# A change to a kernel

A Trainium2 kernel in raw Bass. Each change is traced through the code before it is run; then its result is given, and at the end why.

## The inputs

From the reference program:

~~~python
kernel_name = 'mk_conv_preact_d4_conv_nhwc128_r2_d8515e'
~~~

The reference program's inputs, by name, type and shape:

~~~text
x: float32 [1, 256, 256, 64]
L0_conv_Wa1: float32 [64, 16]
L0_conv_ba1: float32 [16]
L0_conv_Wa2: float32 [64, 16]
L0_conv_ba2: float32 [16]
L0_conv_Wb1: float32 [64, 16]
L0_conv_bb1: float32 [16]
L0_conv_Wb2: float32 [64, 16]
L0_conv_bb2: float32 [16]
L0_conv_ln2_g: float32 [16]
L0_conv_ln2_b: float32 [16]
L0_conv_Wg: float32 [64, 64]
L0_conv_bg: float32 [64]
L0_conv_Wz: float32 [16, 64]
L0_conv_bz: float32 [64]
L1_conv_mask: float32 [1, 256, 256]
L1_conv_pi_w: float32 [64, 64]
L1_conv_gi_w: float32 [64, 64]
L1_conv_pi_b: float32 [64]
L1_conv_gi_b: float32 [64]
L1_conv_po_w: float32 [64, 32]
L1_conv_go_w: float32 [64, 32]
L1_conv_po_b: float32 [64]
L1_conv_go_b: float32 [64]
L1_conv_ni_w: float32 [64]
L1_conv_ni_b: float32 [64]
L1_conv_no_w: float32 [32]
L1_conv_no_b: float32 [32]
L2_conv_norm_in_w: float32 [64]
L2_conv_norm_in_b: float32 [64]
L2_conv_g_in_w: float32 [128, 64]
L2_conv_p_in_w: float32 [128, 64]
L2_conv_g_out_w: float32 [64, 64]
L2_conv_norm_out_w: float32 [64]
L2_conv_norm_out_b: float32 [64]
L2_conv_p_out_w: float32 [64, 64]
L3_conv_src_mask: float32 [1, 256]
L3_conv_norm_scale: float32 [64]
L3_conv_norm_bias: float32 [64]
L3_conv_W_left: float32 [64, 64]
L3_conv_b_left: float32 [64]
L3_conv_W_right: float32 [64, 64]
L3_conv_b_right: float32 [64]
L3_conv_W_lgate: float32 [64, 64]
L3_conv_b_lgate: float32 [64]
L3_conv_W_rgate: float32 [64, 64]
L3_conv_b_rgate: float32 [64]
L3_conv_W_ogate: float32 [64, 64]
L3_conv_b_ogate: float32 [64]
L3_conv_out_norm_scale: float32 [64]
L3_conv_out_norm_bias: float32 [64]
L3_conv_W_out: float32 [64, 64]
L3_conv_b_out: float32 [64]
~~~

## The kernel

This version passes the check below. Parts that the changes do not touch are left out, as marked.

~~~python
from contextlib import ExitStack
import numpy as np
import concourse.bass as bass
# ... lines 4 to 10 stand in the diff
P = 128
N = 256
C = 64
HALF = N * N // 2
T = 512
NT = HALF // T
# ... lines 17 to 24 stand in the diff
def constants():
    k = np.zeros((P, K_ALL), np.float32)
    row = np.arange(P)
    k[:, K_ID:K_ID + P] = np.eye(P)
    for at, n in ((K_C64, 64), (K_C32, 32), (K_C16, 16)):
# ... lines 30 to 35 stand in the diff
        for j in range(JP if nq == 1 else tiles):
            for part in range(3):
                for q in range(nq):
                    for h in range(2):
                        col = K_SEL + (at + j) * P + q * 2 * cz + h * cz
                        if nq == 1:
# ... lines 42 to 46 left out
def known(eng, value):
    return value if isinstance(value, int) else eng.snap(value)
def at_least(eng, sem, value):
    if not isinstance(value, int) or value > 0:
        eng.wait_ge(sem, value)
class Steps:
    def __init__(self, sem):
        self.sem, self.n = sem, 0
    def done(self, instruction):
        instruction.then_inc(self.sem, 1)
        self.n += 1
    def wait(self, eng):
        at_least(eng, self.sem, self.n)
# ... lines 60 to 63 left out
WEIGHTS = RAW + ["zc"]
SLOT = {name: n for n, name in enumerate(WEIGHTS)}
# ... lines 66 to 79 left out
BIAS = {name: n for n, (name, _, _) in enumerate(FOLDED)}
PROJECTIONS = {1: ["gi", "pi"], 2: ["g2", "p2"], 3: ["g3", "p3"]}
OUTPUT_GATE = {2: "go2", 3: "go3"}
STACKED = ["g2", "p2", "g3", "p3"]
class Core:
    def __init__(self, nc, ctx, ins, out):
        self.nc, self.ins, self.out = nc, ins, out
        self.spent = []
        def sb(name, shape, dt=F32):
            return ctx.enter_context(nc.sbuf_tensor(name, shape, dt))
        self.xT = sb("xT", [P, HALF])
        self.w = sb("w", [P, len(WEIGHTS), P])
# ... lines 92 to 108 stand in the diff
        self.gate_d = nc.dram_tensor("gate_rows", (P, PITCH), F32).ap()
        self.rstd_d = nc.dram_tensor("rstd_parts", (3, 2 * HALF), BF16).ap()
    def area(self, shape, at, dt=F32):
        n = int(np.prod(shape))
        words = n if dt == F32 else (n + 1) // 2
        ap = self.work[:, at:at + words]
        if dt != F32:
            ap = ap.bitcast(dt)
        if len(shape) == 2:
            ap = ap.rearrange("p (a b) -> p a b", a=shape[0])
        if len(shape) == 3:
            ap = ap.rearrange("p (a b c) -> p a b c", a=shape[0], b=shape[1])
        assert at + words <= self.work.shape[1], (shape, at)
        return ap, at + words
    def sems(self, phase, names):
        if not self.spent or self.spent[-1][0] != phase:
            if len(self.spent) >= 2:
                for s in self.spent[-2][1]:
                    self.nc.gpsimd.sem_clear(s)
            if len(self.spent) >= 3:
                for s in self.spent[-3][1]:
                    self.nc.release_semaphore(s)
            self.spent.append((phase, []))
        found = [self.nc.alloc_semaphore(f"{phase}_{n}") for n in names.split()]
        self.spent[-1][1].extend(found)
        return found
# ... lines 135 to 150 left out
        for name, raw, at in (("g2", "g_in_w", 0), ("p2", "p_in_w", 0), ("go2", "g_out_w", h * C),
                              ("pout", "p_out_w", h * C)):
            put(name, h * C, at, ins[f"L2_conv_{raw}"].T)
        for name, raw, at in (("g3", "lgate", 0), ("g3", "rgate", C), ("p3", "left", 0), ("p3", "right", C),
                              ("go3", "ogate", h * C), ("wout", "out", h * C)):
            put(name, h * C, at, ins[f"L3_conv_W_{raw}"])
    return w
def vector_layout(ins):
# ... lines 159 to 163 left out
    layer = {**dict.fromkeys(VECTORS[1:5], "L0"), **dict.fromkeys(VECTORS[5:13], "L1"),
             **dict.fromkeys(VECTORS[13:17], "L2"), **dict.fromkeys(VECTORS[17:], "L3")}
    for name, l in layer.items():
        sides = {"b_gates": ("b_lgate", "b_rgate"), "b_values": ("b_left", "b_right")}.get(name, (name,))
        raw = np.concatenate([ins[f"{l}_conv_{side}"] for side in sides])
        v[:, VEC[name]] = np.tile(raw, P // raw.shape[0])
    return v
def load_weights(core):
    nc, ins, bank = core.nc, core.ins, core.bank
    consts, at = core.area([K_ALL], 0)
    zc_t, at = core.area([P], at)
    w = lambda name: core.w[:, SLOT[name], :]
    col = lambda name: core.vec[:, VEC[name]:VEC[name] + 1]
    def columns(names, first=0, last=None):
        at = SLOT[names[0]]
        return core.w[:, at + first:at + (last or len(names)), :].rearrange("p n m -> p (n m)")
    cuts = [(n, a, min(a + 4, len(f[0]))) for n, f in enumerate(FOLDS) for a in range(0, len(f[0]), 4)]
    with ExitStack() as ctx:
        landed, placed, zc_made, bias_mm, bias_sb, turned, scaled, centred, kept = core.sems(
# ... lines 183 to 185 left out
        def _(sp):
            sp.dma_start(core.w[:, 0:len(RAW), :], ins["weights"]).then_inc(landed, 16)
            sp.dma_start(core.vec[:, :], ins["vectors"]).then_inc(landed, 16)
        @block.tensor
        def _(pe):
            pe.wait_ge(landed, 48)
            for n, (name, _, shift) in enumerate(FOLDED):
                rows = slice(0, C if name in STACKED else P)
                mm = pe.matmul(bank[0][:, n:n + 1], w(name)[rows, :], col(shift)[rows, :], start=True, stop=True)
            mm.then_inc(bias_mm, 1)
            pe.wait_ge(zc_made, 1)
            pe.transpose(bank[1][:, 0:P], zc_t, consts[:, K_ID:K_ID + P]).then_inc(turned, 1)
            for n, (f, first, last) in enumerate(cuts):
# ... lines 199 to 201 left out
                pe.matmul(bank[2 + n % 4][:, 0:(last - first) * P], consts[:, centre:centre + P],
                          columns(names, first, last), start=True, stop=True).then_inc(centred, 1)
        @block.vector
        def _(dve):
            dve.wait_ge(landed, 48)
            dve.tensor_scalar(zc_t, consts[:, K_C64:K_C64 + P], col("out_norm_scale"), None,
                              ALU.mult).then_inc(zc_made, 1)
            dve.wait_ge(bias_mm, 1)
            for names, _, scale, _, _ in FOLDS:
                dve.tensor_scalar(columns(names), columns(names), col(scale), None, ALU.mult).then_inc(scaled, 1)
            for n, (name, b, _) in enumerate(FOLDED):
                if b:
                    ins_ = dve.tensor_tensor(core.bias[:, n:n + 1], bank[0][:, n:n + 1], col(b), ALU.add)
                else:
                    ins_ = dve.tensor_copy(core.bias[:, n:n + 1], bank[0][:, n:n + 1])
                ins_.then_inc(bias_sb, 1)
            dve.wait_ge(turned, 1)
            dve.tensor_copy(w("zc"), bank[1][:, 0:P]).then_inc(placed, 1)
            dve.tensor_copy(core.sel[:, :, :].rearrange("p a b -> p (a b)"), consts[:, K_SEL:K_ALL]).then_inc(placed, 1)
        @block.scalar
        def _(act):
# ... lines 223 to 229 stand in the diff
                nc.scalar.copy(columns(FOLDS[f][0], first, last), bank[2 + n % 4][:, 0:(last - first) * P]
                               ).then_inc(kept, 1)
def enter(core):
    nc, bank = core.nc, core.bank
    KC = 8
    x = core.ins["x"].rearrange("a (h p) (n k) c -> (a n) p h k c", h=2, k=KC)
    loads = N // KC
    xin, at = core.area([4, 2 * KC * C], 0)
    xpix, at = core.area([4, KC * 2 * C], at)
    xT = core.xT[:, :].rearrange("q (p k) -> q p k", k=N)
    with ExitStack() as ctx:
        paired_v, paired_a, turned, kept, counted = core.sems("enter", "paired_v paired_a turned kept counted")
        landed = core.sems("enter", "in0 in1 in2 in3")
# ... lines 243 to 249 left out
        def pairs(i, b):
            return (paired_v, paired_a)[b % 2], 2 * i + b // 2 + 1
        def pair(eng, copy, i, b):
            eng.wait_ge(landed[b], 32 * i + 32)
            at_least(eng, turned, 8 * i + 2 * b - 6)
            copy(xpix[:, b, :].rearrange("p (k h c) -> p h k c", k=KC, h=2),
                 xin[:, b, :].rearrange("p (h k c) -> p h k c", k=KC, h=2)).then_inc(pairs(i, b)[0], 1)
# ... lines 257 to 261 left out
        def _(sp):
            def load(i, b):
                n_at = known(sp, 4 * i + b)
                if not isinstance(i, int):
                    sem, value = pairs(i, b)
# ... lines 267 to 273 left out
        def _(pe):
            def turn(i, b):
                sem, value = pairs(i, b)
                pe.wait_ge(sem, value)
                for half in range(2):
                    at_least(pe, kept, 8 * i + 2 * b + half - 7)
                    for k in range(4):
                        at = (4 * half + k) * P
                        mm = pe.transpose(bank[2 * b + half][:, k * P:(k + 1) * P], xpix[:, b, at:at + P],
# ... lines 283 to 317 left out
def fold_group_norm(core, layer):
    nc, bank = core.nc, core.bank
    f = core.fold
    mean_var, gmean, dev, spread, gvar, r, b = (f[:, 0:2], f[:, 2:3], f[:, 3:4], f[:, 4:5], f[:, 5:6], f[:, 6:7], f[:, 7:8])
    b12, bg, ub = f[:, 8:9], f[:, 9:10], f[:, 10:11]
    w = lambda name: core.w[:, SLOT[name], :]
    with ExitStack() as ctx:
        dve_s, pe_s, pow_s = core.sems(f"fold{layer}", "dve pe pow")
        block = ctx.enter_context(nc.Block())
        @block.vector
        def _(dve):
            step = Steps(dve_s)
# ... lines 330 to 332 left out
            step.wait(dve)
            step.done(dve.tensor_tensor(dev, mean_var[:, 0:1], gmean, ALU.subtract))
            step.wait(dve)
            step.done(dve.scalar_tensor_tensor(out=spread, in0=dev, scalar=dev, in1=mean_var[:, 1:2],
                                               op0=ALU.mult, op1=ALU.add))
            dve.wait_ge(pe_s, 2)
            step.done(dve.tensor_scalar(gvar, bank[1][:, 0:1], core.cols[:, 0:1], None, ALU.add))
            dve.wait_ge(pow_s, 1)
            step.done(dve.scalar_tensor_tensor(out=b, in0=gmean, scalar=-1.0, in1=r, op0=ALU.mult, op1=ALU.mult))
            if layer == 0:
                dve.wait_ge(pe_s, 4)
                step.done(dve.tensor_scalar(w("w12"), w("w12"), r, None, ALU.mult))
                step.done(dve.tensor_scalar(w("wg"), w("wg"), r, None, ALU.mult))
                step.done(dve.tensor_tensor(b12, bank[2][:, 0:1], core.vec[:, VEC["b12"]:VEC["b12"] + 1], ALU.add))
                step.done(dve.tensor_tensor(bg, bank[3][:, 0:1], core.vec[:, VEC["bg"]:VEC["bg"] + 1], ALU.add))
            else:
# ... lines 349 to 363 stand in the diff
            pool.wait_ge(dve_s, 5)
            pool.tensor_tensor(r, gvar, core.cols[:, 2:3], ALU.pow).then_inc(pow_s, 1)
        @block.tensor
        def _(pe):
            pe.wait_ge(dve_s, 1)
            pe.matmul(bank[0][:, 0:1], core.grp[:, :], mean_var[:, 0:1], start=True, stop=True).then_inc(pe_s, 1)
# ... lines 370 to 378 left out
def project0(core, b12):
    nc, bank, xT = core.nc, core.bank, core.xT
    first, at = core.area([4, T], 0)
    prod, at = core.area([4, T], at)
    hid, at = core.area([4, T], at)
    wst = core.w[:, SLOT["w12"], :]
    dst = core.hid_d[0:64, 0:HALF].rearrange("q (n s t) -> n q s t", s=8, t=T)
# ... lines 386 to 391 left out
    with ExitStack() as ctx:
        mm, one, two, act_s = core.sems("proj0", "mm one two act")
        stored = core.sems("proj0", "st0 st1 st2 st3")
        block = ctx.enter_context(nc.Block())
        @block.tensor
        def _(pe):
            def pair(p, b):
                for k in range(2):
                    t = 2 * p + k
                    at_least(pe, two, t - 3)
                    pe.matmul(bank[2 * (b % 2) + k][:, :], wst, xT[:, ds(t * T, T)], start=True,
                              stop=True).then_inc(mm, 1)
            each_pair(pe.Fori, pair)
        @block.scalar
        def _(act):
            def factors(p, b):
                for k in range(2):
                    t, f = 2 * p + k, 2 * (b % 2) + k
                    act.wait_ge(mm, t + 1)
                    at_least(act, two, t - 3)
                    nc.scalar.activation(first[0:64, f, :], bank[f][0:64, :], ACT.Identity,
                                         bias=b12[0:64, :]).then_inc(one, 1)
            def sigmoid(p, b):
                act.wait_ge(two, 2 * p + 2)
                at_least(act, stored[b], 8 * (p - b))
                nc.scalar.activation(hid[:, b, :], prod[:, b, :], ACT.Sigmoid).then_inc(act_s, 1)
            def pair(p, b):
                factors(p, b)
                if not (isinstance(p, int) and p == 0):
                    sigmoid(p - 1, (b - 1) % 4)
# ... lines 422 to 424 left out
        def _(dve):
            def pair(p, b):
                for k in range(2):
                    f = 2 * (b % 2) + k
                    dve.wait_ge(one, 2 * p + k + 1)
                    at_least(dve, act_s, p - 3)
                    dve.scalar_tensor_tensor(out=prod[64 * k:64 * k + 64, b, :], in0=bank[f][64:128, :],
                                             scalar=b12[64:128, :], in1=first[0:64, f, :], op0=ALU.add,
                                             op1=ALU.mult).then_inc(two, 1)
            each_pair(dve.Fori, pair)
        @block.sync
        def _(sp):
            with sp.Fori(0, NT // 8) as i:
                for b in range(4):
                    i_at = known(sp, i)
                    sp.wait_ge(act_s, 4 * i + b + 1)
                    for k in range(2):
                        sp.dma_start(dst[ds(i_at, 1), :, 2 * b + k, :].rearrange("a q t -> q (a t)"),
# ... lines 443 to 680 stand in the diff
        landed, rep, made = core.sems(f"mask{layer}", "landed rep made")
        block = ctx.enter_context(nc.Block())
        if layer == 1:
            @block.sync
            def _(sp):
                sp.dma_start(mask, core.ins["L1_conv_mask"].rearrange("a (h p) k -> p (a h) k", h=2)).then_inc(landed, 16)
            @block.tensor
            def _(pe):
                pe.wait_ge(landed, 16)
                for kk in range(2):
                    for r in range(2):
                        mm = pe.transpose(core.bank[0][:, kk * N + r * P:kk * N + r * P + P],
                                          mask[:, r, kk * P:kk * P + P], core.ident[:, :])
                mm.then_inc(rep, 1)
            @block.vector
            def _(dve):
                dve.wait_ge(rep, 1)
                dve.tensor_copy(mask_t, core.bank[0][:, :]).then_inc(made, 1)
                dve.wait_ge(made, 1)
            return
        m = core.ins["L3_conv_src_mask"]
        m2, at = core.area([P], 6000)
        m1, at = core.area([N], at)
        ones, at = core.area([P], at)
# ... lines 705 to 710 left out
        def _(pe):
            pe.wait_ge(landed, 32)
            pe.transpose(core.bank[0][:, 0:2], m2[0:2, :], core.ident[0:2, 0:2]).then_inc(rep, 1)
            pe.wait_ge(made, 1)
            pe.matmul(core.bank[1][:, 0:N], ones[0:1, :], m1[0:1, :], start=True, stop=True).then_inc(rep, 1)
        @block.vector
        def _(dve):
            dve.memset(ones[0:1, :], 1.0).then_inc(made, 1)
            dve.wait_ge(rep, 1)
            dve.tensor_copy(mcol, core.bank[0][:, 0:2]).then_inc(made, 1)
            dve.wait_ge(rep, 2)
            dve.wait_ge(made, 2)
            dve.tensor_tensor(msq, mcol, mcol, ALU.mult).then_inc(made, 1)
# ... lines 724 to 726 left out
def mix(core, layer, part, channels, rows, offsets, turns, z_row, cz, mask, mask_t, sums):
    nc, bank = core.nc, core.bank
    s1, s2 = sums
    shift, msq = core.fold[:, 11:12], core.fold[:, 8:10]
    at = 4 * 2 * N
    ab, at = core.area([8, 2 * N], at)
    tt, at = core.area([4, 2 * N], at)
    zs, at = core.area([2, 2 * N], at)
    sq, at = core.area([2, 2 * N], at)
    src = [r.rearrange("(h m) (p k) -> m p h k", h=2, k=N) for r in rows]
# ... lines 737 to 739 left out
    TB = [[bank[0], bank[1]], [bank[2], bank[3]]]
    ZB = [bank[4], bank[5]]
    with ExitStack() as ctx:
        (masked_a, masked_b, turn_mm, ta_sb, tb_sb, z_mm, z_sb, sq_sb, s1_sb, s2_sb, begun, shifted) = core.sems(
            f"mix{layer}{part}", "masked_a masked_b turn_mm ta_sb tb_sb z_mm z_sb sq_sb s1_sb s2_sb begun shifted")
        landed = core.sems(f"mix{layer}{part}", "in0 in1 in2 in3")
        stored = core.sems(f"mix{layer}{part}", "st0 st1")
# ... lines 747 to 756 left out
        def exists(c):
            return not isinstance(c, int) or 0 <= c < channels
# ... lines 759 to 902 left out
    at = 4 * 2 * N
    root, at = core.area([2 * N], at)
    var, at = core.area([2 * N], at)
    rec, at = core.area([2 * N], at)
    parts, at = core.area([3, 2 * N], at, BF16)
    eps = core.cols[:, 1:2] if layer == 3 else core.cols[:, 0:1]
    flat_mask = mask.rearrange("p h k -> p (h k)")
    with ExitStack() as ctx:
        dve_s, ready, rooted, split, stored = core.sems(f"var{layer}", "dve ready rooted split stored")
# ... lines 912 to 947 left out
def finish(core, layer, nq, bg):
    nc, bank, xT = core.nc, core.bank, core.xT
    cz = C // nq
    J = SETS[nq]
    sets = NT // nq
    groups = sets // J
    out_w = {0: [f"wz{q}" for q in range(4)], 1: ["po0", "po1"], 2: ["pout"], 3: ["wout"]}[layer]
    stored_gate = layer >= 2
    FAC, GB, OB = [bank[0], bank[1]], [bank[2], bank[3]], bank[4:8]
    z, at = core.area([2, J, T], 0)
    gate, at = core.area([2, J, T] if stored_gate else [4, T], at)
    parts, at = core.area([2, T], at, BF16)
    zn, at = core.area([2, T], at)
    TERMS = 2 if stored_gate else 4
    term, at = core.area([TERMS, T], at)
    w = lambda name: core.w[:, SLOT[name], :]
    bias = lambda name: core.bias[:, BIAS[name]:BIAS[name] + 1]
# ... lines 965 to 985 left out
        at = j * nq + q - n
# ... lines 987 to 997 left out
    with ExitStack() as ctx:
        fac_mm, zn_sb, gate_mm, gate_sb, out_mm, term_sb, x_sb, stat_sb, cen_mm, cen_sb, zeroed = core.sems(
            f"fin{layer}", "fac_mm zn_sb gate_mm gate_sb out_mm term_sb x_sb stat_sb cen_mm cen_sb zeroed")
# ... lines 1001 to 1033 left out
            def factor(g, e, j):
                if j == 0:
                    pe.wait_ge(landed[e], 8 * z_loads * (g - e) + 16 * z_loads)
                at_least(pe, zn_sb, g * J + j - 1)
                pe.matmul(FAC[j % 2][:, :], core.sel[:, SEL[nq] + j, :], parts[:, e, :], start=True,
                          stop=True).then_inc(fac_mm, 1)
# ... lines 1040 to 1102 left out
        def _(dve):
            def statistics(g, j, q):
                t = number(g, j, q)
                dve.wait_ge(x_sb, t + 1)
                dve.bn_stats(core.stats[:, ds(t, 1), :].rearrange("p a s -> p (a s)"),
                             xT[:, columns(g, j, q)]).then_inc(stat_sb, 1)
            def normed(g, e, j):
                s = g * J + j
                if j == 0:
                    dve.wait_ge(landed[e], 8 * z_loads * (g - e) + 16 * z_loads)
                dve.wait_ge(fac_mm, s + 1)
                at_least(dve, out_mm if layer < 3 else cen_mm, nq * (s - 1))
                dve.tensor_tensor(zn[:, j % 2, :], FAC[j % 2][:, :], z[:, e, j, :], ALU.mult).then_inc(zn_sb, 1)
# ... lines 1116 to 1132 left out
            def one_set(g, e, j):
# ... lines 1134 to 1136 left out
                if layer == 3:
                    gated(g, e, j)
                    before = earlier(g, j, 0, 2)
# ... lines 1140 to 1142 left out
                for q in range(nq):
# ... lines 1144 to 1149 left out
                    before = earlier(g, j, q, 2)
# ... lines 1151 to 1161 left out
def leave(core):
    nc, bank = core.nc, core.bank
    KC = 8
    dst = core.out.rearrange("a (h p) (n k) c -> (a n) p h k c", h=2, k=KC)
    stores = N // KC
    res, at = core.area([4, 2 * KC * C], 0)
    xT = core.xT[:, :].rearrange("q (p k) -> q p k", k=N)
# ... lines 1169 to 1174 left out
    with ExitStack() as ctx:
        turned, kept_a, kept_v = core.sems("leave", "turned kept_a kept_v")
        stored = core.sems("leave", "st0 st1 st2 st3")
# ... lines 1178 to 1180 left out
        def _(pe):
            for n in range(stores):
                for half in range(2):
                    at_least(pe, kept[half], n - 3)
                    for k in range(4):
                        mm = pe.transpose(bank[2 * (n % 4) + half][:, k * P:(k + 1) * P],
                                          xT[:, :, n * KC + 4 * half + k], core.ident[:, :])
                    mm.then_inc(turned, 1)
        def keep(half, eng, copy):
            def one(n, b):
                eng.wait_ge(turned, 2 * n + half + 1)
# ... lines 1192 to 1203 left out
        def _(sp):
            with sp.Fori(0, stores // 4) as i:
                for b in range(4):
# ... lines 1207 to 1209 left out
                    for h in range(2):
                        sp.dma_start(dst[ds(at, 1), :, h, :, :].rearrange("a p k c -> p (a k c)"),
                                     res[:, b, h * KC * C:(h + 1) * KC * C]).then_inc(stored[b], 16)
            for s in stored:
                sp.wait_ge(s, 8 * stores)
def build(nc, ins, out):
    with ExitStack() as ctx:
        core = Core(nc, ctx, ins, out)
        sums = [core.area([2 * N], n * 2 * N)[0] for n in range(2)]
        mask, at = core.area([2, N], 2 * 2 * N)
        mask_t, _ = core.area([2 * N], at)
        rows = lambda first, n: core.hid_d[first:first + n, 0:HALF]
        load_weights(core)
        enter(core)
        b12, bg, _, _ = fold_group_norm(core, 0)
        project0(core, b12)
        mix(core, 0, 0, 16, (rows(0, 64), rows(0, 64)), (0, 16), (True, False), 0, 16, None, None, sums)
# ... lines 1227 to 1245 stand in the diff
        finish(core, 3, 1, None)
        leave(core)
def kernel(**inputs):
    import concourse.bacc as bacc
    from concourse.bass_utils import run_bass_kernel_spmd
    nc = bacc.Bacc("TRN2", target_bir_lowering=False, num_devices=1)
# ... lines 1252 to 1254 left out
    for name, a in {**used, "weights": weight_layout(inputs), "vectors": vector_layout(inputs),
# ... lines 1256 to 1258 left out
        ins[name] = nc.dram_tensor(f"in_{name}", a.shape, mybir.dt.from_np(a.dtype), kind="ExternalInput").ap()
# ... lines 1260 to 1263 left out
~~~

## The check

Each version is built for the chip and then run in the instruction-level simulator with its race detector on. The run must end, and the outputs must be finite and agree with the reference within bounds. A version can fail by a data race, a semaphore race, a deadlock, NaN or inf, wrong values, a read of memory that it has not written, or a refusal by the build. The simulator fills memory that was never written with NaN and refuses most reads of bytes that still belong to an earlier tile.

## Change 1, to the kernel above

~~~diff
--- before.py
+++ after.py
@@ -4,7 +4,6 @@
 from concourse import mybir
 F32 = mybir.dt.float32
 BF16 = mybir.dt.bfloat16
-F32R = mybir.dt.float32r
 ALU = mybir.AluOpType
 ACT = mybir.ActivationFunctionType
 ds = bass.ds
@@ -17,8 +16,10 @@
 JP = 16
 SETS = {1: 4, 2: 4, 4: 2}
 PITCH = HALF + 1024
-K_ID, K_C64, K_C32, K_C16, K_GRP, K_SUM, K_EPS5, K_EPS6, K_POW, K_SEL = (
-    0, 128, 256, 384, 512, 640, 702, 703, 704, 705)
+WIN = 2 * (JP - 1) + 32
+K_ID, K_C64, K_C32, K_C16, K_GRP, K_SUM = 0, 128, 256, 384, 512, 640
+K_EPS5 = K_SUM + 2 * WIN
+K_EPS6, K_POW, K_SEL = K_EPS5 + 1, K_EPS5 + 2, K_EPS5 + 3
 NSEL = JP + SETS[2] + SETS[4]
 K_ALL = K_SEL + NSEL * P
 SEL = {1: 0, 2: JP, 4: JP + SETS[2]}
@@ -30,6 +31,7 @@
         k[:, at:at + P] = np.eye(P) - (row[:, None] // n == row[None] // n) / n
     k[:, K_GRP:K_GRP + P] = (row[:, None] % C // 2 == row[None] % C // 2) / 4
     k[row, K_SUM + 2 * (JP - 1) + row // C] = 1 / C
+    k[row, K_SUM + WIN + 2 * (JP - 1) + 1 - row // C] = 1 / C
     k[:, K_EPS5], k[:, K_EPS6], k[:, K_POW] = 1e-5, 1e-6, -0.5
     for nq, at in SEL.items():
         cz, tiles = C // nq, SETS[nq]
@@ -92,17 +94,14 @@
         self.ident = sb("ident", [P, P])
         self.c64 = sb("c64", [P, P])
         self.grp = sb("grp", [P, P])
-        self.summer = sb("summer", [P, 2 * (JP - 1) + 32], F32R)
+        self.summer = sb("summer", [P, 2 * WIN])
         self.cols = sb("cols", [P, 3])
         self.sel = sb("sel", [P, NSEL, P], BF16)
         self.vec = sb("vec", [P, len(VECTORS)])
         self.bias = sb("bias", [P, len(FOLDED)])
         self.stats = sb("stats", [P, NT, 6])
         self.fold = sb("fold", [P, 16])
-        self.w_hi = sb("w_hi", [P, 2, P], F32R)
-        self.w_lo = sb("w_lo", [P, 2, P], F32R)
-        self.x_parts = sb("x_parts", [P, 4, 2, T], F32R)
-        self.work = sb("work", [P, 10752])
+        self.work = sb("work", [P, 15296])
         self.bank = [ctx.enter_context(nc.psum_tensor(f"bank{n}", [P, T], F32)) for n in range(8)]
         self.hid_d = nc.dram_tensor("hidden_rows", (2 * P, PITCH), F32).ap()
         self.z_d = nc.dram_tensor("z_rows", (P, PITCH), F32).ap()
@@ -223,7 +222,7 @@
             act.dma_start(consts, ins["constants"]).then_inc(landed, 16)
             act.wait_ge(landed, 48)
             for dst, at, n in ((core.ident, K_ID, P), (core.c64, K_C64, P), (core.grp, K_GRP, P),
-                               (core.summer, K_SUM, 2 * (JP - 1) + 32), (core.cols, K_EPS5, 3)):
+                               (core.summer, K_SUM, 2 * WIN), (core.cols, K_EPS5, 3)):
                 nc.scalar.copy(dst[:, :], consts[:, at:at + n]).then_inc(placed, 1)
             for n, (f, first, last) in enumerate(cuts):
                 act.wait_ge(centred, n + 1)
@@ -349,15 +348,7 @@
                 step.done(dve.tensor_scalar(w("center"), core.c64[:, :], r, None, ALU.mult))
                 dve.wait_ge(pe_s, 3)
                 step.done(dve.tensor_copy(ub, bank[2][:, 0:1]))
-                names = PROJECTIONS[layer]
-                raw = core.w[:, SLOT[names[0]]:SLOT[names[0]] + len(names), :]
-                hi, lo = core.w_hi[:, 0:len(names), :], core.w_lo[:, 0:len(names), :]
-                step.done(dve.tensor_scalar(hi, raw, r, None, ALU.mult))
-                step.wait(dve)
-                step.done(dve.scalar_tensor_tensor(out=lo, in0=raw, scalar=r, in1=hi.bitcast(F32), op0=ALU.mult,
-                                                   op1=ALU.subtract))
-                if layer in OUTPUT_GATE:
-                    name = OUTPUT_GATE[layer]
+                for name in PROJECTIONS[layer] + ([OUTPUT_GATE[layer]] if layer in OUTPUT_GATE else []):
                     step.done(dve.tensor_scalar(w(name), w(name), r, None, ALU.mult))
         @block.gpsimd
         def _(pool):
@@ -443,238 +434,241 @@
                                      hid[64 * k:64 * k + 64, b, :]).then_inc(stored[b], 16)
             for s in stored:
                 sp.wait_ge(s, 32 * (NT // 8))
-def project(core, layer, gates, values, ub, gmean):
+def project(core, layer, gate_w, value_w, ogate_w, ub, gmean):
     nc, bank, xT = core.nc, core.bank, core.xT
-    stacked = layer >= 2
-    NG, NV = len(gates), len(values)
-    LAG = 3
-    SPLIT = 9
-    U, STAT, VB = bank[0:2], bank[2], bank[6:8]
+    stacked = ogate_w is not None
+    NV = 2 if stacked else 1
+    NG = 3 if stacked else 1
+    STEP = 2 * NG
+    H = 8
+    LEAD = 3
+    U, STAT = [bank[0], bank[1], bank[4], bank[5]], [bank[2], bank[6]]
     FAC = [bank[3], bank[2]]
-    GB = [bank[4], bank[5], bank[0], bank[1]]
-    h, at = core.area([4, T], 0)
+    GB = [bank[4], bank[5], bank[0], bank[1]] if stacked else [bank[4], bank[5]]
+    VB = bank[6:8] if stacked else [bank[6], bank[7], bank[0], bank[1]]
+    h, at = core.area([H, T], 0)
     sq = h
-    rows, at = core.area([T], at)
-    rec, rest, sd = (rows[32 * n:32 * n + 32, :] for n in range(3))
-    three, at = core.area([T], at, BF16)
-    parts, at = core.area([NT // JP, T], at, BF16)
+    sd, at = core.area([T], at)
+    rec, at = core.area([T], at)
+    rest, at = core.area([T], at)
+    three, at = core.area([3, T], at, BF16)
+    parts, at = core.area([2, NT // JP, T], at, BF16)
     res, at = core.area([4, NG * T], at)
-    x_parts = core.x_parts
     groups = NT // JP
-    eps = core.cols[0:32, 1:2] if layer == 3 else core.cols[0:32, 0:1]
+    eps = core.cols[:, 1:2] if layer == 3 else core.cols[:, 0:1]
     w = lambda name: core.w[:, SLOT[name], :]
-    rows_of = [slice(0, C), slice(C, 2 * C)] if stacked else [slice(0, P)]
     bias = lambda name: core.bias[:, BIAS[name]:BIAS[name] + 1]
-    w_part = {name: (core.w_hi[:, n, :], core.w_lo[:, n, :]) for n, name in enumerate(PROJECTIONS[layer])}
-    gate_of = [NG - NV + v for v in range(NV)]
+    lower, upper = slice(0, C), slice(C, 2 * C)
     result = lambda j, m: res[:, j % 4, m * T:m * T + T]
-    group_parts = lambda g: parts[:, ds(g, 1), :].rearrange("p a t -> p (a t)")
-    dsts = ([core.gate_d, core.hid_d[0:P, :], core.hid_d[P:2 * P, :]] if stacked else [core.hid_d[0:P, :]])
-    def statistics(loop, body):
-        for g in range(2):
-            for j in range(JP):
-                body(g, j)
-        with loop(2, groups) as g:
-            for j in range(JP):
-                body(g, j)
-    def projections(loop, body):
-        for j in range(JP):
+    stores = (NG, NG + 1)
+    def pairs(loop, body):
+        for j in range(0, JP, 2):
             body(0, j)
         with loop(1, groups - 1) as g:
-            for j in range(JP):
+            for j in range(0, JP, 2):
                 body(g, j)
-        for j in range(JP):
+        for j in range(0, JP, 2):
             body(groups - 1, j)
-    def within(t, n=NT):
-        return not isinstance(t, int) or t < n
+    def exists(t):
+        return not isinstance(t, int) or t < NT
     with ExitStack() as ctx:
-        (u_mm, sq_sb, sq_hi_sb, sq_lo_sb, sum_mm, sd_sb, split_s, fac_mm, h_sb, hi_sb, lo_sb, gate_mm, val_mm,
-         gate_sb, val_sb, zeroed) = core.sems(f"proj{layer}", "u_mm sq_sb sq_hi_sb sq_lo_sb sum_mm sd_sb split fac_mm "
-                                              "h_sb hi_sb lo_sb gate_mm val_mm gate_sb val_sb zeroed")
+        (u_mm, sq_sb, sum_mm, sd_sb, rec_sb, split, fac_mm, h_sb, gate_mm, val_mm, gate_sb, val_sb, zeroed) = core.sems(
+            f"proj{layer}", "u_mm sq_sb sum_mm sd_sb rec_sb split fac_mm h_sb gate_mm val_mm gate_sb val_sb zeroed")
+        parts_in = core.sems(f"proj{layer}", "parts0 parts1")
         stored = core.sems(f"proj{layer}", "st0 st1 st2 st3")
         block = ctx.enter_context(nc.Block())
-        def buffer_free(eng, t):
-            if isinstance(t, int) and t < 4:
-                eng.wait_ge(sum_mm, NT - 3 + t)
-            else:
-                eng.wait_ge(val_mm, NV * (t - 3))
-        def high(act, t, j):
-            act.wait_ge(h_sb, t + 1)
-            buffer_free(act, t)
-            nc.scalar.copy(x_parts[:, j % 4, 0, :], h[:, j % 4, :]).then_inc(hi_sb, 1)
         @block.tensor
         def _(pe):
-            def mean_square(t, g, j):
-                pe.wait_ge(sq_lo_sb, t + 1)
-                if j == 0:
-                    at_least(pe, sd_sb, g)
-                window = core.summer[:, 2 * (JP - 1 - j):2 * (JP - 1 - j) + 32]
-                pe.matmul(STAT[0:32, :], window, x_parts[:, j % 4, 0, :], start=(j == 0), stop=False)
-                pe.matmul(STAT[0:32, :], window, x_parts[:, j % 4, 1, :], start=False,
-                          stop=(j == JP - 1)).then_inc(sum_mm, 1)
-            def statistic(g, j):
+            def two_tiles(outs, weights, movings, made):
+                for out, x, first, second in ((outs[0], movings[0], lower, upper), (outs[1], movings[1], upper, lower)):
+                    pe.matmul(out[first, :], weights[lower, lower], x[lower, :], start=True, stop=True)
+                    pe.matmul(out[second, :], weights[upper, upper], x[upper, :], start=True,
+                              stop=True).then_inc(made, 1)
+            def centered(s):
+                for k in range(2):
+                    at_least(pe, sq_sb, 4 * (s - 1) + 2 * k + 2)
+                    columns = [(JP * (2 * k + n) + s) * T for n in range(2)]
+                    two_tiles(U[2 * k:2 * k + 2], w("center"), [xT[:, at:at + T] for at in columns], u_mm)
+            def mean_squares(s):
+                pe.wait_ge(sq_sb, 4 * s + 4)
+                for q in range(4):
+                    window = WIN * (q % 2) + 2 * (JP - 1 - s)
+                    mm = pe.matmul(STAT[s // 8][32 * q:32 * q + 32, :], core.summer[:, window:window + 32],
+                                   sq[:, 4 * (s % 2) + q, :], start=(s % 8 == 0), stop=(s % 8 == 7))
+                mm.then_inc(sum_mm, 1)
+            def factor(t, g, j):
+                if t in (0, JP // 2):
+                    pe.wait_ge(parts_in[t // (JP // 2)], 16 * 12)
+                if t == 1:
+                    pe.wait_ge(sd_sb, 1)
+                at_least(pe, h_sb, t - 1)
+                pe.matmul(FAC[j % 2][:, :], core.sel[:, SEL[1] + j, :],
+                          parts[:, j // (JP // 2), g, :], start=True, stop=True).then_inc(fac_mm, 1)
+            def ahead(g, j):
                 t = g * JP + j
-                at_least(pe, sq_sb, t - 1)
-                pe.matmul(U[j % 2][:, :], w("center"), xT[:, ds(t * T, T)], start=True, stop=True).then_inc(u_mm, 1)
-                if j >= LAG:
-                    mean_square(t - LAG, g, j - LAG)
-                elif not (isinstance(g, int) and g == 0):
-                    mean_square(t - LAG, g - 1, j - LAG + JP)
-            def factor(t, g, j):
-                if j == 0:
-                    pe.wait_ge(split_s, SPLIT * (g + 1))
-                if isinstance(t, int) and t == 1:
-                    pe.wait_ge(sd_sb, groups)
-                at_least(pe, h_sb, t - 1)
-                pe.matmul(FAC[j % 2][:, :], core.sel[:, SEL[1] + j, :], group_parts(g), start=True,
-                          stop=True).then_inc(fac_mm, 1)
-            def products(outs, name, j, rows, made):
-                w_hi, w_lo = w_part[name]
-                hi, lo = x_parts[:, j % 4, 0, :], x_parts[:, j % 4, 1, :]
-                terms = ((w_hi, hi), (w_lo, hi), (w_hi, lo))
-                for k, (weights, moving) in enumerate(terms):
-                    for out, r in zip(outs, rows):
-                        mm = pe.matmul(out, weights[r, :], moving[r, :], start=(k == 0), stop=(k == 2))
-                        if k == 2:
-                            mm.then_inc(made, 1)
-            def projection(g, j):
+                if t < NT:
+                    factor(t, t // JP, t % JP)
+            def both_halves(outs, name, j, made):
+                for out, r in zip(outs, (lower, upper)):
+                    pe.matmul(out[:, :], w(name)[r, :], h[r, j % H, :], start=True, stop=True).then_inc(made, 1)
+            def gate_banks(n):
+                return [GB[n % 4], GB[(n + 1) % 4]]
+            def pair(g, j):
                 t = g * JP + j
-                if j < JP - 3:
-                    factor(t + 3, g, j + 3)
-                elif within(g + 1, groups):
-                    factor(t + 3, g + 1, j + 3 - JP)
-                pe.wait_ge(lo_sb, t + 1)
-                bank_of = lambda m: GB[(NG * j + m) % 4][:, :]
-                if stacked:
-                    at_least(pe, gate_sb, NG * t - 3)
-                    pe.matmul(bank_of(0), w(gates[0]), h[:, j % 4, :], start=True, stop=True).then_inc(gate_mm, 1)
-                at_least(pe, gate_sb, NG * t + NG - 4)
-                products([bank_of(m) for m in gate_of], gates[-1], j, rows_of, gate_mm)
-                at_least(pe, val_sb, NV * t if stacked else t - 1)
-                products([VB[(NV * j + v) % 2][:, :] for v in range(NV)], values[0], j, rows_of, val_mm)
-            statistics(pe.Fori, statistic)
+                first = t == 0
+                for n in range(2):
+                    ahead(g, j + LEAD + n)
+                if first:
+                    pe.wait_ge(sq_sb, NT)
+                if not stacked:
+                    pe.wait_ge(h_sb, t + 2)
+                    two = [h[:, j % H, :], h[:, j % H + 1, :]]
+                    at_least(pe, gate_sb, t)
+                    two_tiles(GB, w(gate_w), two, gate_mm)
+                    at_least(pe, val_sb, t - 2)
+                    if first:
+                        pe.wait_ge(sd_sb, 2)
+                    two_tiles([VB[j % 4], VB[j % 4 + 1]], w(value_w), two, val_mm)
+                    return
+                n = 3 * t
+                k = 3 * j
+                pe.wait_ge(h_sb, t + 1)
+                at_least(pe, gate_sb, n - 2)
+                both_halves(gate_banks(k), gate_w, j, gate_mm)
+                at_least(pe, val_sb, 2 * t)
+                if first:
+                    pe.wait_ge(sd_sb, 2)
+                both_halves(VB, value_w, j, val_mm)
+                pe.wait_ge(h_sb, t + 2)
+                at_least(pe, gate_sb, n)
+                two_tiles(gate_banks(k + 2), w(ogate_w), [h[:, j % H, :], h[:, j % H + 1, :]], gate_mm)
+                at_least(pe, gate_sb, n + 2)
+                both_halves(gate_banks(k + 4), gate_w, j + 1, gate_mm)
+                at_least(pe, val_sb, 2 * t + 2)
+                both_halves(VB, value_w, j + 1, val_mm)
+            for s in range(JP):
+                centered(s)
+                if s:
+                    mean_squares(s - 1)
             factor(0, 0, 0)
-            for t in range(NT - LAG, NT):
-                mean_square(t, groups - 1, t % JP)
             factor(1, 0, 1)
+            mean_squares(JP - 1)
             factor(2, 0, 2)
-            projections(pe.Fori, projection)
+            for u in range(NT // 2):
+                pair(2 * u // JP, 2 * u % JP)
         @block.scalar
         def _(act):
-            def high_square(t, j):
-                act.wait_ge(sq_sb, t + 1)
-                at_least(act, sum_mm, t - 3)
-                nc.scalar.copy(x_parts[:, j % 4, 0, :], sq[:, j % 4, :]).then_inc(sq_hi_sb, 1)
-            def root(g):
-                act.wait_ge(sum_mm, JP * g + JP)
-                at_least(act, split_s, SPLIT * (g - 1) + 4)
-                nc.scalar.activation(sd, STAT[0:32, :], ACT.Sqrt, bias=eps).then_inc(sd_sb, 1)
-            def statistic(g, j):
+            def squares(s):
+                at_least(act, sum_mm, s - 1)
+                for q in range(4):
+                    act.wait_ge(u_mm, 4 * s + q + 1)
+                    nc.scalar.activation(sq[:, 4 * (s % 2) + q, :], U[q][:, :], ACT.Square, bias=ub).then_inc(sq_sb, 1)
+            def root(x):
+                act.wait_ge(sum_mm, 8 * (x + 1))
+                at_least(act, rec_sb, x)
+                nc.scalar.activation(sd, STAT[x][:, :], ACT.Sqrt, bias=eps).then_inc(sd_sb, 1)
+            def pair(g, j):
                 t = g * JP + j
-                behind = not (isinstance(g, int) and g == 0)
-                if j == LAG and behind:
-                    root(g - 1)
-                act.wait_ge(u_mm, t + 1)
-                at_least(act, sq_lo_sb, t - 3)
-                nc.scalar.activation(sq[:, j % 4, :], U[j % 2][:, :], ACT.Square, bias=ub).then_inc(sq_sb, 1)
-                if j or behind:
-                    high_square(t - 1, j - 1)
-            def projection(g, j):
-                t = g * JP + j
-                if within(t + 2):
-                    high(act, t + 2, j + 2)
-                for m in range(NG):
-                    act.wait_ge(gate_mm, NG * t + m + 1)
-                    if m == 0:
-                        at_least(act, stored[j % 4], 16 * NG * (JP // 4 * g + j // 4))
-                    nc.scalar.activation(result(j, m), GB[(NG * j + m) % 4][:, :],
-                                         ACT.Sigmoid, bias=bias(gates[m])).then_inc(gate_sb, 1)
-            statistics(act.Fori, statistic)
-            high_square(NT - 1, NT - 1)
-            high(act, 0, 0)
-            root(groups - 1)
-            high(act, 1, 1)
-            projections(act.Fori, projection)
+                before = lambda n: 16 * stores[n] * (JP // 4 * g + j // 4)
+                def sigmoid(n, name, tile, column):
+                    act.wait_ge(gate_mm, NG * t + n + 1)
+                    nc.scalar.activation(result(tile, column), GB[(NG * j + n) % len(GB)][:, :], ACT.Sigmoid,
+                                         bias=bias(name)).then_inc(gate_sb, 1)
+                at_least(act, stored[j % 4], before(0))
+                if not stacked:
+                    sigmoid(0, gate_w, j, 0)
+                    at_least(act, stored[j % 4 + 1], before(1))
+                    sigmoid(1, gate_w, j + 1, 0)
+                    return
+                sigmoid(0, gate_w, j, 1)
+                sigmoid(1, gate_w, j, 2)
+                sigmoid(2, ogate_w, j, 0)
+                at_least(act, stored[j % 4 + 1], before(1))
+                sigmoid(3, ogate_w, j + 1, 0)
+                sigmoid(4, gate_w, j + 1, 1)
+                sigmoid(5, gate_w, j + 1, 2)
+            for s in range(JP):
+                squares(s)
+                if s == 9:
+                    root(0)
+            root(1)
+            pairs(act.Fori, pair)
         @block.gpsimd
         def _(pool):
-            def low(t, j):
-                pool.wait_ge(hi_sb, t + 1)
-                buffer_free(pool, t)
-                pool.tensor_tensor(x_parts[:, j % 4, 1, :], h[:, j % 4, :], x_parts[:, j % 4, 0, :].bitcast(F32),
-                                   ALU.subtract).then_inc(lo_sb, 1)
-            def projection(g, j):
-                if within(g * JP + j + 2):
-                    low(g * JP + j + 2, j + 2)
-            low(0, 0)
-            low(1, 1)
-            projections(pool.Fori, projection)
+            a, b, c = (three[:, n, :] for n in range(3))
+            for x in range(2):
+                pool.wait_ge(rec_sb, x + 1)
+                if x:
+                    pool.wait_ge(parts_in[0], 16 * 12)
+                pool.tensor_copy(a, rec).then_inc(split, 1)
+                pool.wait_ge(split, 4 * x + 1)
+                pool.tensor_tensor(rest, rec, a, ALU.subtract).then_inc(split, 1)
+                pool.wait_ge(split, 4 * x + 2)
+                pool.tensor_copy(b, rest).then_inc(split, 1)
+                pool.wait_ge(split, 4 * x + 3)
+                pool.tensor_tensor(c, rest, b, ALU.subtract).then_inc(split, 1)
         @block.vector
         def _(dve):
-            def split(g, step):
-                a, b, c = (three[32 * n:32 * n + 32, :] for n in range(3))
-                if step < 4:
-                    if step == 0:
-                        dve.wait_ge(sd_sb, g + 1)
-                    k = slice(step * T // 4, (step + 1) * T // 4)
-                    dve.reciprocal(rec[:, k], sd[:, k]).then_inc(split_s, 1)
-                    return
-                dve.wait_ge(split_s, SPLIT * g + step)
-                if step == 4:
-                    dve.tensor_copy(a, rec).then_inc(split_s, 1)
-                if step == 5:
-                    dve.tensor_tensor(rest, rec, a, ALU.subtract).then_inc(split_s, 1)
-                if step == 6:
-                    dve.tensor_copy(b, rest).then_inc(split_s, 1)
-                if step == 7:
-                    dve.tensor_tensor(c, rest, b, ALU.subtract).then_inc(split_s, 1)
-                if step == 8:
-                    dve.tensor_copy(group_parts(g)[0:96, :], three[0:96, :]).then_inc(split_s, 1)
-            def statistic(g, j):
-                t = g * JP + j
-                dve.wait_ge(sq_hi_sb, t + 1)
-                at_least(dve, sum_mm, t - 3)
-                dve.tensor_tensor(x_parts[:, j % 4, 1, :], sq[:, j % 4, :], x_parts[:, j % 4, 0, :].bitcast(F32),
-                                  ALU.subtract).then_inc(sq_lo_sb, 1)
-                if LAG < j <= LAG + SPLIT and not (isinstance(g, int) and g == 0):
-                    split(g - 1, j - LAG - 1)
+            def inverse(x):
+                dve.wait_ge(sd_sb, x + 1)
+                at_least(dve, split, 4 * x)
+                dve.reciprocal(rec, sd).then_inc(rec_sb, 1)
             def normed(t, j):
                 dve.wait_ge(fac_mm, t + 1)
-                if isinstance(t, int) and t < 4:
-                    dve.wait_ge(sum_mm, NT - 3 + t)
-                elif stacked:
-                    dve.wait_ge(gate_mm, NG * (t - 3))
-                else:
-                    dve.wait_ge(lo_sb, t - 3)
-                dve.scalar_tensor_tensor(out=h[:, j % 4, :], in0=xT[:, ds(t * T, T)], scalar=gmean,
+                if isinstance(t, int) and t < LEAD:
+                    dve.wait_ge(sum_mm, JP - 1)
+                if isinstance(t, int) and t == LEAD:
+                    dve.wait_ge(sum_mm, JP)
+                dve.scalar_tensor_tensor(out=h[:, j % H, :], in0=xT[:, ds(t * T, T)], scalar=gmean,
                                          in1=FAC[j % 2][:, :], op0=ALU.subtract, op1=ALU.mult).then_inc(h_sb, 1)
-            def projection(g, j):
+            def tile(g, j):
                 t = g * JP + j
-                if within(t + 3):
-                    normed(t + 3, j + 3)
-                if isinstance(g, int) and g == 0 and j < SPLIT:
-                    split(groups - 1, j)
+                if exists(t + LEAD):
+                    normed(t + LEAD, j + LEAD)
                 for m in range(NV):
                     dve.wait_ge(val_mm, NV * t + m + 1)
-                    dve.wait_ge(gate_sb, NG * t + gate_of[m] + 1)
-                    r = result(j, gate_of[m])
-                    dve.scalar_tensor_tensor(out=r, in0=VB[(NV * j + m) % 2][:, :], scalar=bias(values[m]),
+                    n = NG * (t - j % 2) + (4 * (j % 2) + m if stacked else j % 2)
+                    dve.wait_ge(gate_sb, n + 1)
+                    r = result(j, m + 1 if stacked else 0)
+                    dve.scalar_tensor_tensor(out=r, in0=VB[(NV * j + m) % len(VB)][:, :], scalar=bias(value_w),
                                              in1=r, op0=ALU.add, op1=ALU.mult).then_inc(val_sb, 1)
+            def pair(g, j):
+                tile(g, j)
+                tile(g, j + 1)
             dve.memset(parts, 0.0).then_inc(zeroed, 1)
-            dve.wait_ge(zeroed, 1)
-            statistics(dve.Fori, statistic)
-            for t in range(3):
+            inverse(0)
+            for t in range(LEAD):
                 normed(t, t)
-            projections(dve.Fori, projection)
+            inverse(1)
+            pairs(dve.Fori, pair)
         @block.sync
         def _(sp):
+            sp.wait_ge(zeroed, 1)
+            for x in range(2):
+                for n, step in enumerate((1, 3, 4)):
+                    sp.wait_ge(split, 4 * x + step)
+                    for q in range(4):
+                        sp.dma_start(parts[32 * n + 16 * x:32 * n + 16 * x + 16, x, q, :],
+                                     three[32 * q + 16 * x:32 * q + 16 * x + 16, n, :]).then_inc(parts_in[x], 16)
             with sp.Fori(0, NT // 4) as i:
                 for k in range(4):
                     at = known(sp, (4 * i + k) * T)
+                    def swapped(dst, src):
+                        if k % 2 == 0:
+                            sp.dma_start(dst[:, ds(at, T)], src).then_inc(stored[k], 16)
+                            return
+                        sp.dma_start(dst[lower, ds(at, T)], src[upper, :]).then_inc(stored[k], 16)
+                        sp.dma_start(dst[upper, ds(at, T)], src[lower, :]).then_inc(stored[k], 16)
                     sp.wait_ge(val_sb, i * (4 * NV) + NV * (k + 1))
-                    for m in range(NG):
-                        sp.dma_start(dsts[m][:, ds(at, T)], result(k, m)).then_inc(stored[k], 16)
-            for s in stored:
-                sp.wait_ge(s, 16 * NG * (NT // 4))
+                    if not stacked:
+                        swapped(core.hid_d[0:P, :], result(k, 0))
+                        continue
+                    for m in range(2):
+                        sp.dma_start(core.hid_d[m * P:m * P + P, ds(at, T)], result(k, m + 1)).then_inc(stored[k], 16)
+                    sp.wait_ge(gate_sb, i * (2 * STEP) + STEP * (k // 2) + 3)
+                    swapped(core.gate_d, result(k, 0))
+            for k, s in enumerate(stored):
+                sp.wait_ge(s, 16 * stores[k % 2] * (NT // 4))
 def make_mask(core, layer, mask, mask_t):
     nc = core.nc
     with ExitStack() as ctx:
@@ -1227,19 +1221,19 @@
         fold_sums(core, 0, 16, mask, sums)
         finish(core, 0, 4, bg)
         _, _, ub, gmean = fold_group_norm(core, 1)
-        project(core, 1, ["gi"], ["pi"], ub, gmean)
+        project(core, 1, "gi", "pi", None, ub, gmean)
         make_mask(core, 1, mask, mask_t)
         mix(core, 1, 0, 16, (rows(0, P), rows(0, P)), (0, 16), (True, True), 0, 32, mask, mask_t, sums)
         mix(core, 1, 1, 16, (rows(0, P), rows(0, P)), (32, 48), (False, False), 16, 32, mask, mask_t, sums)
         fold_sums(core, 1, 32, mask, sums)
         finish(core, 1, 2, None)
         _, _, ub, gmean = fold_group_norm(core, 2)
-        project(core, 2, ["go2", "g2", "g2"], ["p2", "p2"], ub, gmean)
+        project(core, 2, "g2", "p2", "go2", ub, gmean)
         mix(core, 2, 0, 64, (rows(0, 2 * P), rows(0, 2 * P)), (0, C), (True, True), 0, 64, None, None, sums)
         fold_sums(core, 2, 64, mask, sums)
         finish(core, 2, 1, None)
         _, _, ub, gmean = fold_group_norm(core, 3)
-        project(core, 3, ["go3", "g3", "g3"], ["p3", "p3"], ub, gmean)
+        project(core, 3, "g3", "p3", "go3", ub, gmean)
         make_mask(core, 3, mask, mask_t)
         mix(core, 3, 0, 64, (rows(0, 2 * P), rows(0, 2 * P)), (0, C), (False, False), 0, 64, mask, mask_t, sums)
         fold_sums(core, 3, 64, mask, sums)
~~~

### Trace

1. The hunks in order.
- `F32R` is dropped. `WIN`=62, `K_EPS5`=764, `K_SEL`=767 and `K_ALL`=3583, with a second summing window in `constants()`.
- `Core`: `summer` becomes [P,124] F32; `w_hi`, `w_lo` and `x_parts` go; `work` grows from 10752 to 15296 words.
- `load_weights`: the copy into `summer` is widened.
- `fold_group_norm`: projection weights are scaled by `r` in place.
- `project`: rewritten. All eight banks, `h` (8 slots), `sd`, `rec`, `rest`, `three`, `parts`, `res`, 13 named semaphores plus `parts_in` and `stored`.
- `build`: new arguments for `project`.

2. Space. The removed or replaced tensors took 16384 (`x_parts`) + 2048 (`w_hi`, `w_lo`) + 248 (`summer`) + 43008 (`work`) = 61688 bytes. The new `work` and `summer` take 61184 + 496 = 61680. The rest is unchanged, so SBUF use does not grow. Inside `work`, stacked: h 4096, three row buffers 1536, `three` 768, `parts` 2048, `res` 6144, total 14592 ≤ 15296. `load_weights` needs 3583+128. Both fit the assert in `area`.

3. Constants. For an even quarter q the window starts at 30-2s, so the nonzero column 30+row//64 becomes 2s+half. For odd q the start is 62+30-2s and the column 62+31-row//64 becomes 2s+1-half. `two_tiles` puts the lower input half into the upper output half for its second tile, which is U[1] or U[3], hence odd q. The reversed window restores the order. `summer` is fully copied from the constants, zeros included.

4. Legality of `two_tiles`. It uses row tile 0 to column tile 0 and row tile 64 to column tile 64 in one bank, then the crossed pair in the other bank. Can the two row tiles collide in a bank? The Trainium skill's PSUM page quotes AWS that different row tiles may not access one bank together, but the measured error there is for one bank × quadrant, and here the halves are different quadrants. `start=True` clears only the written quadrants, so the halves do not disturb each other. A residual doubt stays about how strictly the simulator reads the AWS sentence. Weight blocks: centring subtracts within 64-blocks (`row//n`), and `go2`, `go3` are placed at `h*C, h*C`. The layout of `gi` and `pi` is left out; the two halves are different image rows, which implies block-diagonal weights.

5. Statistics, first trips. `centered(0)` waits for nothing and fills banks 0,1,4,5, with `u_mm` 1..4 raised after each bank's second half. The TensorE page states that matmuls complete in program order, so one increment covers both halves. `squares(0)` waits `4*s+q+1`. `centered(1)` waits `sq_sb` 2, then 4, so each bank pair has been read. `mean_squares(0)` waits 4. `squares(2)` reuses slots 0..3 and waits `sum_mm` 1, which is `mean_squares(0)`. At s=15 it waits 14, which is the count after s=13. The slots close.

6. `STAT`. s=0..7 accumulate in bank 2 and s=8..15 in bank 6, each quadrant with its own start. Rows not selected receive zero, so the root sees eps and stays finite. `root(0)` follows `squares(9)` and needs `sum_mm` 8; PE reaches `mean_squares(7)` after `centered(8)`, which needs only `squares(7)`. No cycle. `root(1)` needs `sum_mm` 16 and `rec_sb` 1.

7. Splitting. DVE `inverse(0)` waits `sd_sb` 1. Pool writes a, rest, b, c with `split` 1..4, waiting on itself between steps, as the GPSIMD page's warning about consecutive Pool instructions requires. SP waits 1, 3, 4, exactly the counts of a, b, c. Twelve DMAs give `parts_in` 192. For x=1 Pool waits `parts_in[0]` 192 before overwriting `three`, and `inverse(1)` waits `split` 4 before overwriting `rec`. Who writes rows 96..127 of `parts`, which PE reads? The memset does, and SP waits `zeroed` before its DMAs. Row 32n+16x+i, slot x, quarter q comes from tile 16q+8x+i//2, and `factor` reads `parts[:, j // (JP // 2), g, :]`, the same placement. The DMA sides are both bf16, plain copies from SP.

8. Hand-over. PE runs `factor(0)` and `factor(1)` before `mean_squares(15)`. `factor(0)` needs parts of x=0 only, hence `sum_mm` 8. `factor(1)` writes bank 2 after `sd_sb` 1. `factor(2)` needs `h_sb` 1: `normed(0)` waits `sum_mm` 15, already raised by `mean_squares(14)`. It writes slot 0, last read by s=14, so that read is covered. Slots 4..7 held s=15, and `normed(3)` waits 16 first. `factor(8)` comes in `pair(0,4)` and waits `parts_in[1]`; `inverse(1)` comes after only `normed(2)`, and `root(1)` before the ACT pairs. No deadlock.

9. Reuse of `h` carries no direct wait: `normed(t+3)` overwrites tile t-5. Before it, DVE in tile t-1 waited for the last `val_mm` of t-1, and PE finishes the pair containing t-5 earlier in its stream. For t=5, slot 0 is freed by `val_mm` of tile 4, in pair 4, after pair 0. That closes.

10. Factor flow. Pair t issues factors t+3 and t+4; factor t+4 needs `h_sb` t+3, that is `normed(t+2)`, made in tile t-1 or the prelude. Tile t+1 needs `fac_mm` t+5, issued by pair t. `FAC` parity and `j % H` agree across groups since 16 divides by both. The last tiles stop through `exists` and `t < NT`.

11. Stacked banks. Gate products of a pair are numbered 3t+0..5 in the order gate, gate, ogate, ogate, gate, gate, in bank (3j+n)%4; ACT reads the same index. Overwriting 3t,3t+1 needs 3t-2 sigmoids (`n - 2`); the middle two need 3t (`n`); the last two need 3t+2. All match. Values wait 2t and 2t+2 on two banks. DVE waits `gate_sb` 3t+m+1 for an even tile and 3(t-1)+4+m+1 for an odd one, matching the ACT order. Bank 6 is released by `sd_sb` 2, banks 0,1,4,5 by `sq_sb` 64.

12. Layer 1. `gate_sb` t frees both gate banks; `val_sb` t-2 frees the value banks of pair t-4. The VB index j%4 agrees on PE and DVE. Bias and `ub` are identical across halves, so swapped tiles get correct values.

13. Stores. Even k issues NG DMAs and odd k NG+1: 1 and 2, or 3 and 4. ACT waits `16*stores[n]*(4g+j//4)`, one completed round. For the gate store SP waits count 3 even when k is odd, though ogate t+1 is the fourth. Is it early? SP first waited `val_sb` for tile t+1, whose DVE step waited for sigmoid 5 of the pair, so the fourth is finished. Final waits multiply by 16 rounds. `swapped` undoes the exchange.

14. Fold. The in-place scaling replaces the split and follows the unchanged `ub` step, and `pool.wait_ge(dve_s, 5)` counts earlier steps only. Biases were built from the weights in `load_weights`. Hidden uses of removed names cannot be traced in left-out lines.

15. Weighing. No fault was found. The riskiest access is the unguarded reuse of `h`, closed by `dve.wait_ge(val_mm, NV * t + m + 1)` of the preceding tile. The remaining doubt is the two row tiles sharing a bank in separate quadrants. The forecast is a pass.

Verdict before the run: it passes the check (chance of passing: 85 in 100).

### Result

The version passed the check. It also gave the right result on a Trainium2 chip.

## Why change 1 passed

A near version failed with a data race:

~~~text
RaceCondition: Single-core race (core 0)
WRITE(work) without proper synchronization with prior op READ(work) which is PE instruction #829, but this WRITE is only synchronized with PE instructions through #818. The current op is SDMA packets on HWDGE queue of SP (qSPDynamicHW) engines 0,1,2,3,4,5,6,7,8,9,10,11,12,13,14,15 (#241 on engine 0).
Prior Instruction I-3742 :  PE Matmult wait:S[proj1_h_sb]>=4 out=[dt.float32@bank2_set:[[512, 128], [1, 512]]] in=[dt.bfloat16@work_set+12800:[[30592, 128], [1, 512]], dt.bfloat16@sel_set+640:[[2816, 128], [1, 128]]] start_tensor_calc=True stop_tensor_calc=True tile_size=(128, 128) tile_position=(0, 0)  update:S[proj1_fac_mm]++1
[cut]
~~~

From that version to this one (the hunks that bear on the fault; 2 others are left out):

~~~diff
--- before.py
+++ after.py
@@ -453,5 +453,5 @@
     rest, at = core.area([T], at)
     three, at = core.area([3, T], at, BF16)
-    parts, at = core.area([NT // JP, T], at, BF16)
+    parts, at = core.area([2, NT // JP, T], at, BF16)
     res, at = core.area([4, NG * T], at)
     groups = NT // JP
@@ -498,18 +498,15 @@
                 mm.then_inc(sum_mm, 1)
             def factor(t, g, j):
-                if isinstance(t, int) and t in (0, JP // 2):
+                if t in (0, JP // 2):
                     pe.wait_ge(parts_in[t // (JP // 2)], 16 * 12)
-                if isinstance(t, int) and t == 1:
+                if t == 1:
                     pe.wait_ge(sd_sb, 1)
                 at_least(pe, h_sb, t - 1)
                 pe.matmul(FAC[j % 2][:, :], core.sel[:, SEL[1] + j, :],
-                          parts[:, ds(g, 1), :].rearrange("p a t -> p (a t)"), start=True, stop=True).then_inc(fac_mm, 1)
+                          parts[:, j // (JP // 2), g, :], start=True, stop=True).then_inc(fac_mm, 1)
             def ahead(g, j):
-                if not exists(g * JP + j):
-                    return
-                if j < JP:
-                    factor(g * JP + j, g, j)
-                else:
-                    factor((g + 1) * JP + j - JP, g + 1, j - JP)
+                t = g * JP + j
+                if t < NT:
+                    factor(t, t // JP, t % JP)
             def both_halves(outs, name, j, made):
                 for out, r in zip(outs, (lower, upper)):
@@ -651,5 +649,5 @@
                     sp.wait_ge(split, 4 * x + step)
                     for q in range(4):
-                        sp.dma_start(parts[32 * n + 16 * x:32 * n + 16 * x + 16, q, :],
+                        sp.dma_start(parts[32 * n + 16 * x:32 * n + 16 * x + 16, x, q, :],
                                      three[32 * q + 16 * x:32 * q + 16 * x + 16, n, :]).then_inc(parts_in[x], 16)
             with sp.Fori(0, NT // 4) as i:
~~~

The delicate place is `parts`. Each factor matmul reads all 128 partitions of one `parts` slice. A zero in `core.sel` discards the value of a row but does not stop the read. Of the two `parts_in` semaphores, factors of tiles 0 to 7 wait for `parts_in[0]` alone. Factors 0 to 2 still precede every x=1 transfer, because `inverse(1)` follows `normed(2)` on DVE, but factors 3 to 7 may run while SP's x=1 transfers are arriving.

The near version gave both halves one slice: SP wrote rows `32 * n + 16 * x` of `parts[..., q, :]`, and PE read `parts[:, ds(g, 1), :]`. The message's read fits: `h_sb>=4` and `sel_set+640` give t=5, and `work_set+12800` is word 6400 (4096+1536+768), the start of `parts`. The write is an SP DMA; its destination is not printed, but it is likely an x=1 row block of that slice, sent with nothing ordering it after factor 5.

Here `parts[32 * n + 16 * x:32 * n + 16 * x + 16, x, q, :]` writes slot x, and `parts[:, j // (JP // 2), g, :]` reads slot 0 for j below 8 and slot 1 above. Slot 1 is first read by factor 8, behind `parts_in[1]` at 192. The rows a slot does not receive hold the memset's zeros, ordered before the DMAs by `zeroed`. The rule comes from the code and the message: a write must be ordered after every earlier read of its bytes, even reads multiplied by zero.

The trace in hindsight. The forecast was right. Step 7 came nearest to deciding it: it matched SP's slot x with PE's slot, but never asked whether x=1 DMAs could meet early factor reads.

Step 15, "The riskiest access is the unguarded reuse of `h`": the near version broke at `parts`, which the separate slots protect.

Step 7, "as the GPSIMD page's warning about consecutive Pool instructions requires": that warning concerns partitions a different core wrote. These Pool operands all start at partition 0, so each core rereads its own 16.

Step 4's block-diagonal `gi` and `pi`, and step 12's equal bias and `ub`, rest partly on left-out lines. The simulator and chip results settle step 4's doubt about row tiles sharing a bank in separate quadrants, for this kernel.

To carry over. When a buffer is filled in two DMA batches and a matmul starts after the first, check whether its operand spans rows the second batch still writes; zero selector weights do not remove that read.
